# A change to a kernel

A Trainium2 kernel in Tile. Each change is traced through the code before it is run; then its result is given, and at the end why.

## The inputs

The reference program's inputs, by name, type and shape:

~~~text
L0_attn_x: float32 [8, 512, 256]
L0_attn_qkv_w: float32 [768, 256]
L0_attn_qkv_b: float32 [768]
L0_attn_w1w: float32 [64, 256]
L0_attn_w2w: float32 [64, 256]
L0_attn_r1w: float32 [64, 256]
L0_attn_r2w: float32 [64, 256]
L0_attn_memv_w: float32 [256, 256]
L0_attn_memv_b: float32 [256]
L0_attn_memg_w: float32 [16, 256]
L0_attn_memg_b: float32 [16]
L0_attn_mem_scale: float32 [16]
L0_attn_iter_mix: float32 []
L0_attn_out_w: float32 [256, 256]
L0_attn_out_b: float32 [256]
L0_attn_decay_logits: float32 [16]
L0_ffn_w1: float32 [4, 256, 1024]
L0_ffn_b1: float32 [4, 1024]
L0_ffn_w2: float32 [4, 1024, 256]
L0_ffn_b2: float32 [4, 256]
L0_ffn_wr: float32 [256, 4]
L0_ffn_br: float32 [4]
~~~

## The kernel

This version passes the check below. Parts that the changes do not touch are left out, as marked.

~~~python
from contextlib import ExitStack
import concourse.bass as bass
import concourse.tile as tile
from concourse import mybir
from concourse._compat import with_exitstack
from concourse.bass_types import dram_disjoint_views
from concourse.masks import make_identity
F32 = mybir.dt.float32
F32R = mybir.dt.float32r
BF16 = mybir.dt.bfloat16
I32 = mybir.dt.int32
AF = mybir.ActivationFunctionType
ALU = mybir.AluOpType
AX = mybir.AxisListType
PSUM = bass.MemoryType.PSUM
DRAM = bass.MemoryType.DRAM
P = 128
B, T, D, H, DH = 8, 512, 256, 16, 16
NC = T // P
KD = D // P
E, HID = 4, 1024
KH = HID // P
NL = 6
LN_EPS = 1e-5
BIG = 1e30
HUGE = 3e38
LEAST = -87.0
SCALE = DH**-0.5
NST = 4
ROW = 3 * DH
MAXROW = P - 2
VW = 32
GT = 256
ZONE = B * T + GT
G = 2 * B * T // GT + E - 1
IDLE = E * ZONE
RW = 264
R_GATE, R_ID = D, D + E
R_G, R_S, R_R, R_A, R_N = 0, 16, 32, 36, 37
L_W1, L_R1, L_W2, L_R2, L_G, L_U, L_N = 0, 96, 192, 288, 384, 400, 496
def f32(ap):
    return ap.bitcast(F32)
@with_exitstack
def tile_plucker_attention_moe(
# ... lines 45 to 64 left out
    dbg=None,
):
    nc = tc.nc
    ET = mybir.EngineType
    keep = ctx.enter_context(tc.tile_pool(name="keep", bufs=1))
    ident = keep.tile([P, P], F32, name="ident")
    make_identity(nc, ident)
    neghalf = keep.tile([P, NC], F32, name="neghalf")
# ... lines 73 to 81 left out
    with ExitStack() as sa:
        cons = sa.enter_context(tc.tile_pool(name="cons", bufs=1))
        sp_ = ExitStack()
        early = sp_.enter_context(tc.tile_pool(name="early", bufs=1, side="right"))
        px = sa.enter_context(tc.tile_pool(name="px", bufs=4))
        dr = sa.enter_context(tc.tile_pool(name="dr", bufs=2, space=DRAM))
        ps_mm = sa.enter_context(tc.tile_pool(name="ps_mm", bufs=3, space=PSUM))
        ps_s = sa.enter_context(tc.tile_pool(name="ps_s", bufs=2, space=PSUM))
        ps_t = sa.enter_context(tc.tile_pool(name="ps_t", bufs=2, space=PSUM))
# ... lines 91 to 93 left out
        xs = {}
        su = ExitStack()
        p1 = p2 = su.enter_context(tc.tile_pool(name="su", bufs=2, side="right"))
        def load_x(b):
            xs[b] = px.tile([P, NC, RW], F32, tag="x", name=f"x{b}")
# ... lines 99 to 103 left out
        def split_weight(src, n, name, eng, st=None, pool=early):
            if st is None:
                st = p2.tile([P, KD, 512], F32, tag="wst", name=f"{name}_st")
# ... lines 107 to 114 left out
        qkb_sb = early.tile([P, 4], F32, name="qkb_sb")
# ... lines 116 to 118 left out
        rowb = cons.tile([P, R_N], F32, name="rowb")
# ... lines 120 to 124 left out
        st = p2.tile([P, KD, 512], F32, tag="wst", name="wvm_st")
# ... lines 126 to 147 left out
        causal = cons.tile([P, T], BF16, name="causal")
# ... lines 149 to 160 left out
        before = cons.tile([P, P], F32, name="before")
# ... lines 162 to 172 left out
        ones_b = cons.tile([P, P], BF16, name="ones_b")
        nc.gpsimd.memset(ones_b, 1.0)
        lower = cons.tile([P, E, E], F32, name="lower")
# ... lines 176 to 178 left out
        qst = [cons.tile([P, 2, 2, T], F32R, name=f"qst{i}") for i in range(NST)]
        kst = [cons.tile([P, 2, T], F32R, name=f"kst{i}") for i in range(NST)]
# ... lines 181 to 205 left out
        cvec = cons.tile([P, D], F32, name="cvec")
# ... lines 207 to 215 left out
        al = cons.tile([P, 2], F32, name="al")
# ... lines 217 to 230 left out
        for i in range(2):
# ... lines 232 to 245 left out
            for c in range(NC):
                at = (i * NC + c) * H
# ... lines 248 to 251 left out
        def three(ps, lhs, rhs, more=False):
            n = 3 * KD
            i = 0
            for k in range(KD):
                for a, w in ((0, 0), (0, 1), (1, 0)):
                    nc.tensor.matmul(
                        ps, lhsT=lhs(a, k), rhs=rhs(w, k),
                        start=(i == 0), stop=(i == n - 1 and not more),
# ... lines 260 to 263 left out
        p2 = sa.enter_context(tc.tile_pool(name="p2", bufs=2))
        e1 = sp_.enter_context(tc.tile_pool(name="e1", bufs=1, side="right"))
        e2 = sp_.enter_context(tc.tile_pool(name="e2", bufs=2, side="right"))
        pm = sp_.enter_context(tc.tile_pool(name="pm", bufs=4, side="right"))
        po = sa.enter_context(tc.tile_pool(name="po", bufs=5))
        mems, scrs, xsps, vals = {}, {}, {}, {}
        def stack(b, g):
            at = (4 * b + g) % NST
            for r in range(2):
                rows_ = slice(64 * r, 64 * r + ROW)
                heads = slice(g % 2 * 4 + r, g % 2 * 4 + r + 3, 2)
                for dst, m in ((qst[at][rows_, :, r, :], g // 2), (kst[at][rows_], 2 + g // 2)):
# ... lines 276 to 281 stand in the diff
            for cc in range(NC // 2):
                tp = mm(f"xtp{b}_{cc}")
                for i in range(2):
                    for k in range(KD):
                        nc.tensor.transpose(
                            tp[:, k * 2 * P + i * P : k * 2 * P + (i + 1) * P],
                            xb[:, 2 * cc + i, k * P : (k + 1) * P], ident,
                        )
                def post(cc=cc, tp=tp):
# ... lines 291 to 299 stand in the diff
                    ps = mm(f"qk{b}_{m}")
                    three(
                        ps,
                        lambda a, k: wqk_s[a][:, k, m * P : (m + 1) * P],
                        lambda w, k: xsp[:, w, k, :],
# ... lines 305 to 325 stand in the diff
            pl = e1.tile([P, NC, L_N], F32, tag="pl", name=f"pl{b}")
            for c in range(NC):
                ps = mm(f"pl{b}_{c}")
                three(
                    ps[:, : L_N - L_R1],
                    lambda a, k: xsp[:, a, k, c * P : (c + 1) * P],
                    lambda w, k: wl_s[w][:, k, :],
                )
                def post(c=c, ps=ps):
                    nc.scalar.copy(pl[:, c, L_R1:], ps[:, : L_N - L_R1])
                    if c < NC - 1:
                        return
                    nc.gpsimd.memset(pl[0:1, 0, L_W1:L_R1], 0.0)
                    nc.sync.dma_start(
                        out=pl[1:P, :, L_W1:L_R1], in_=pl[0 : P - 1, :, L_U:]
                    )
                    nc.sync.dma_start(
# ... lines 343 to 351 stand in the diff
        def remember(b):
            pl = vals.pop((b, "pl"))
            a1 = pl[:, :, L_W1:L_W2].rearrange("p c (g n) -> p c g n", n=6)
            a2 = pl[:, :, L_W2:L_G].rearrange("p c (g n) -> p c g n", n=6)
            G = 2 * H
            t1 = e1.tile([P, NC, G, NL], F32, tag="t1", name=f"t1_{b}")
            t2 = e1.tile([P, NC, G, NL], F32, tag="t2", name=f"t2_{b}")
            wide = [P, NC, G, 3]
            pool = nc.gpsimd
# ... lines 361 to 366 stand in the diff
            yield
# ... lines 368 to 373 stand in the diff
            yield
# ... lines 375 to 380 stand in the diff
                    t1[:, :, H:, hi : hi + 3],
                    t2[:, :, H:, hi : hi + 3],
                    ALU.subtract,
                )
# ... lines 385 to 400 stand in the diff
            pool.tensor_tensor(
                sw, rn[:, 0, :].rearrange("p (c h) -> p c h", h=H), dec[:, 1], ALU.mult
            )
            both = [P, 2, NC, H, NL]
            lws_lrd = e1.tile(both, F32, tag="t1", name=f"lws_lrd{b}")
            lws, lrd = lws_lrd[:, 0], lws_lrd[:, 1]
            rdm_mix = e1.tile(both, F32, tag="t2", name=f"rdm_mix{b}")
            rdm, mix = rdm_mix[:, 0], rdm_mix[:, 1]
            pool.tensor_tensor(lws, lw, sw.unsqueeze(3).to_broadcast(full), ALU.mult)
            ous = {}
            def outer(c):
                ous[c] = ou = e2.tile([P, NO], F32, tag="ou", name=f"ou{b}_{c}")
                mat = [P, H, NL, NL]
                pool.tensor_tensor(
                    ou.rearrange("p (h i j) -> p h i j", h=H, i=NL),
                    lws[:, c].unsqueeze(3).to_broadcast(mat),
# ... lines 417 to 424 stand in the diff
            for c in range(NC):
                ou = ous.pop(c)
                for hf in range(2):
                    cols = slice(hf * (NO // 2), (hf + 1) * (NO // 2))
                    ps = mm(f"cum{b}_{c}_{hf}")
                    nc.tensor.matmul(
                        ps[:, : NO // 2], lhsT=before, rhs=ou[:, cols],
                        start=True, stop=(run is None),
                    )
                    if run is not None:
                        nc.tensor.matmul(
                            ps[:, : NO // 2], lhsT=ones, rhs=run[:, cols], start=False, stop=True
# ... lines 437 to 439 left out
                    if (c, hf) == (0, 1):
                        run = ou
                    if (c, hf) == (1, 0):
                        new = e1.tile([P, NO], F32, tag="run", name=f"run{b}")
                        pool.tensor_tensor(new, run, ou, ALU.add)
                    if (c, hf) == (1, 1):
                        run = new
                    if (c, hf) == (2, 1):
                        pool.tensor_tensor(run, run, ou, ALU.add)
                    def post(c=c, hf=hf, ps=ps):
                        pv = ps[:, : NO // 2].rearrange("p (h i j) -> p h i j", h=H // 2, i=NL)
                        hs = slice(hf * (H // 2), (hf + 1) * (H // 2))
                        nc.vector.tensor_tensor(
                            pv, pv,
                            lrd[:, c, hs, :].unsqueeze(2).to_broadcast([P, H // 2, NL, NL]),
                            ALU.mult,
                        )
# ... lines 457 to 488 stand in the diff
                nc.vector.scalar_tensor_tensor(
                    y, mems.pop((b, c)), gated[:, c : c + 1], y, ALU.mult, ALU.add
                )
                if c == 1:
                    yield
            yield
        def values(b):
            xsp = xsps.pop(b)
            vp = vps[b % 2]
            for c in range(NC):
                ps = mm(f"vm{b}_{c}")
                three(
                    ps,
                    lambda a, k: xsp[:, a, k, c * P : (c + 1) * P],
                    lambda w, k: wvm_s[w][:, k, :],
                    more=True,
                )
                nc.tensor.matmul(ps[:, D:], lhsT=one2, rhs=mbr, start=False, stop=True)
                def post(c=c, ps=ps):
                    nc.scalar.copy(
                        vp[:, c, :, 0:DH], ps[:, :D].rearrange("p (h d) -> p h d", d=DH)
# ... lines 510 to 515 stand in the diff
            at, p, r = (4 * b + h // 4) % NST, h % 4 // 2, h % 2
# ... lines 517 to 536 stand in the diff
                yield
# ... lines 538 to 562 stand in the diff
            at = (4 * b + g) % NST
            pts = {}
            def bank(i, heads):
                w = T if i < 2 else 2 * P
                if heads[0] == 0:
                    pts[i] = p2.tile([P, 4, w], F32, tag=f"pt{w}", name=f"pt{b}_{g}_{i}")
                st = ps_t.tile([P, T], F32, tag="t", name=f"st{b}_{g}_{i}_{heads[0]}")
# ... lines 570 to 581 stand in the diff
                    pts[i][:, heads[0] :: 2, :w][:, : len(heads)],
                    st.rearrange("p (j q) -> p j q", q=w),
                    AF.Exp, scale=SCALE,
                )
                if (i, heads) in ((0, (3,)), (1, (3,)), (2, (1, 3))):
                    for _, at0 in SHARE[i]:
                        diag = pts[i][:, :, at0 : at0 + P]
# ... lines 589 to 592 left out
            def sums(i):
                if i == 0:
                    outs[b, g, "ps"] = ps_o.tile([P, T], F32, tag="o", name=f"o{b}_{g}")
                o = outs[b, g, "ps"]
                for kc, at0 in SHARE[i]:
                    for j in range(4):
                        nc.tensor.matmul(
                            o[32 * j : 32 * j + VW, kc * P :],
                            lhsT=vps[b % 2][:, kc, 4 * g + j, :],
                            rhs=pts[i][:, j, at0 : at0 + T - kc * P],
                            start=(i == 0), stop=(i == 2),
                            tile_position=(0, 32 * j),
                        )
                if i == 2:
                    outs[b, g] = po.tile([P, T], F32, tag="oT", name=f"oT{b}_{g}")
                    nc.scalar.copy(outs[b, g], outs.pop((b, g, "ps")))
            return bank, sums
# ... lines 610 to 617 stand in the diff
                for g in range(4):
                    nc.tensor.transpose(
                        tp[:, g * P : (g + 1) * P], outs[b, g][:, c * P : (c + 1) * P], ident
                    )
                def after():
                    tv = tp.rearrange("p (h w) -> p h w", w=VW)
                    rr = p2.tile([P, H, 1], F32, tag="rr", name=f"rr{b}_{c}")
                    nc.vector.reciprocal(rr, tv[:, :, DH : DH + 1])
                    so[c] = p2.tile([P, D], F32, tag="so", name=f"so{b}_{c}")
                    nc.vector.tensor_tensor(
                        so[c].rearrange("p (h d) -> p h d", h=H), tv[:, :, :DH],
                        rr.to_broadcast([P, H, DH]), ALU.mult,
                    )
                return after
            def back(c):
                tp = mm(f"sotp{b}_{c}")
                for k in range(KD):
                    nc.tensor.transpose(
                        tp[:, k * P : (k + 1) * P], so[c][:, k * P : (k + 1) * P], ident
                    )
# ... lines 638 to 646 stand in the diff
                three(
                    ps[:, :D],
# ... lines 649 to 673 stand in the diff
            for c in range(NC):
                yield back(c)
                if c + 2 < NC:
                    yield turn(c + 2)
                if c > 0:
                    yield out_(c - 1)
            yield out_(NC - 1)
        def route(b):
            row = xs[b]
            y = row[:, :, :D]
# ... lines 684 to 694 left out
            for cc in range(NC // 2):
                if cc == 1:
                    lps = mm(f"lg{b}")
                    logits(0)
                tp = mm(f"x1tp{b}_{cc}")
                for i in range(2):
                    for k in range(KD):
                        nc.tensor.transpose(
                            tp[:, k * 2 * P + i * P : k * 2 * P + (i + 1) * P],
                            y[:, 2 * cc + i, k * P : (k + 1) * P], ident,
                        )
                def after(cc=cc, tp=tp):
                    x1T[cc] = p1.tile([P, KD, 2 * P], F32, tag="x1T", name=f"x1T{b}_{cc}")
                    nc.scalar.copy(x1T[cc], tp.rearrange("p (k t) -> p k t", k=KD))
                yield after
            nc.sync.dma_start(
                out=acc[b * T : (b + 1) * T, :].rearrange("(c p) d -> p c d", p=P), in_=y
            )
            logits(1)
# ... lines 714 to 760 stand in the diff
            nc.tensor.matmul(
# ... lines 762 to 771 stand in the diff
                nc.vector.tensor_tensor(
                    place, pps[:, : NC * E].rearrange("p (c e) -> p c e", e=E),
                    ends.unsqueeze(1).to_broadcast(few), ALU.add,
                )
                nc.vector.tensor_tensor(ends, pps[:, NC * E : n], ends, ALU.add)
                atf = p2.tile([P, 2, NC], F32, tag="atf", name=f"atf{b}")
                for k in range(2):
                    mine = p2.tile(few, F32, tag="mine", name=f"mine{b}_{k}")
                    nc.vector.scalar_tensor_tensor(
                        mine, rank, float(k), place, ALU.is_equal, ALU.mult
                    )
                    nc.vector.tensor_reduce(atf[:, k, :], mine, AX.X, ALU.add)
                nc.vector.tensor_copy(at, atf)
            yield places
            for c in range(NC):
                for k in range(2):
                    nc.gpsimd.indirect_dma_start(
                        out=ways[(b * NC + c) * 2 + k],
                        out_offset=bass.IndirectOffsetOnAxis(ap=at[:, k, c : c + 1], axis=0),
# ... lines 791 to 795 left out
        def expert_weights(pool, raws):
            w2r.append(pool.tile([P, E, 2, KH, D], F32R, name="w2r"))
            csum.append(pool.tile([P, D], F32, name="csum"))
# ... lines 799 to 803 left out
            got = {}
            def load(i):
                e, q = pieces[i]
                got[i] = raws.tile([P, n, D], F32, tag="raw", name=f"w2raw{e}_{q}")
# ... lines 808 to 815 left out
            for i, (e, q) in enumerate(pieces):
# ... lines 817 to 819 left out
                for k in range(n):
# ... lines 821 to 823 left out
                    else:
                        nc.vector.scalar_tensor_tensor(
                            part, raw[:, k, :], by, part, ALU.mult, ALU.add
                        )
                nc.vector.tensor_tensor(
                    w[:, e, 1, ms, :], raw, f32(w[:, e, 0, ms, :]), ALU.subtract
# ... lines 830 to 832 left out
                if i % 2:
                    yield
# ... lines 835 to 837 left out
                    ps[:, :D], lhsT=ones, rhs=parts[:, i, :], start=(i == 0), stop=False
                )
            nc.tensor.matmul(ps[:, :D], lhsT=ones[:E, :], rhs=bb, start=False, stop=True)
            def post():
                nc.vector.tensor_copy(cs, ps[:, :D])
            yield post
# ... lines 844 to 878 stand in the diff
        }
        def step(kind, b):
            if not 0 <= b < B:
                return
            if (kind, b) not in work:
# ... lines 884 to 890 stand in the diff
                if k in "XLVM":
                    step(k, b + 1)
# ... lines 893 to 906 stand in the diff
                        if k == "g":
# ... lines 908 to 921 stand in the diff
                q = s + LAG
                if h == 0 and b + 1 < B:
                    load_x(b + 1)
                if q % 4 == 0 and 8 <= q < 16 * B:
                    stack(q // 16, q % 16 // 4)
                if s == 16 * (B - 1) + 7:
                    sp_.close()
                    last = ctx.enter_context(
                        tc.tile_pool(name="last", bufs=1, side="right", reuse_waits="tile")
                    )
                    raws = sa.enter_context(
                        tc.tile_pool(name="raws", bufs=2, side="right", reuse_waits="tile")
                    )
                    work["W"] = expert_weights(last, raws)
                banks, sums = [], []
                w, i = divmod(s - LAG, 4)
                if 0 <= w < 4 * B:
                    if i == 0:
# ... lines 940 to 965 stand in the diff
        f1 = sb.enter_context(tc.tile_pool(name="f1", bufs=1, reuse_waits="tile"))
        f2 = sb.enter_context(tc.tile_pool(name="f2", bufs=2, reuse_waits="tile"))
        f3 = sb.enter_context(tc.tile_pool(name="f3", bufs=3, reuse_waits="tile"))
        f6 = sb.enter_context(tc.tile_pool(name="f6", bufs=6, reuse_waits="tile"))
        f8 = sb.enter_context(tc.tile_pool(name="f8", bufs=8, reuse_waits="tile"))
        ps_x = sb.enter_context(tc.tile_pool(name="ps_x", bufs=1, space=PSUM, reuse_waits="tile"))
# ... lines 972 to 976 left out
        steps = small([P, B * T // GT], "steps")
        stepi = small([P, B * T // GT], "stepi", I32)
        nc.gpsimd.iota(stepi, pattern=[[GT, B * T // GT]], base=0, channel_multiplier=0)
        nc.vector.tensor_copy(steps, stepi)
        gi = small([P, G], "gi", I32)
        nc.gpsimd.iota(gi, pattern=[[1, G]], base=0, channel_multiplier=0)
        gf = small([P, G], "gf")
# ... lines 984 to 986 left out
        TG = GT // P
# ... lines 988 to 998 left out
        for e in range(E):
            end = nc.values_load(
# ... lines 1001 to 1041 left out
        def fetch_rows(g):
# ... lines 1043 to 1045 left out
            at = nc.values_load(reg[0:1, 0, g : g + 1], engines=[ET.SP], min_val=0, max_val=IDLE)
# ... lines 1047 to 1063 left out
        def split(g, k):
            w1g, raw = group[g]["w1g"], group[g]["raw"][:, k, :]
            nc.scalar.copy(w1g[:, 0, k, :], raw)
            nc.vector.tensor_tensor(w1g[:, 1, k, :], raw, f32(w1g[:, 0, k, :]), ALU.subtract)
        def gather(g):
# ... lines 1069 to 1074 left out
            mine = f2.tile([P, TG, E], F32, tag="mine", name=f"mine{g}")
# ... lines 1076 to 1082 left out
        def turn(g):
            xg = group[g]["xg"]
            tp = ps_x.tile([P, KD, GT], F32, tag="x", name=f"xt{g}")
# ... lines 1086 to 1090 left out
            xsp = f2.tile([P, 2, KD, GT], F32R, tag="xsp", name=f"xgs{g}")
# ... lines 1092 to 1128 left out
            gr["ps", c] = ps = ps_y.tile([P, D], F32, tag="y", name=f"y{g}_{c}")
# ... lines 1130 to 1147 left out
        def finish(g):
# ... lines 1149 to 1154 left out
            st = f2.tile([P, TG, 6], F32, tag="st", name=f"st{g}")
            mv = f2.tile([P, TG, 2], F32, tag="mv", name=f"mv{g}")
# ... lines 1157 to 1160 left out
            ve = f2.tile([P, TG], F32, tag="ve", name=f"ve{g}")
            nc.vector.tensor_scalar(ve, mv[:, :, 1], LN_EPS, None, ALU.add)
            rstd = f2.tile([P, TG], F32, tag="rstd", name=f"rstd{g}")
# ... lines 1164 to 1170 left out
            first = list(ended)
# ... lines 1172 to 1274 left out
def kernel(**inputs):
# ... lines 1276 to 1279 left out
    for name, v in arrays_of(inputs).items():
        feeds[f"in_{name}"] = v
        dt = mybir.dt.from_np(v.dtype)
        args.append(nc.dram_tensor(f"in_{name}", v.shape, dt, kind="ExternalInput").ap())
    args.append(nc.dram_tensor("out_y", (B * T + GT, D), F32, kind="ExternalOutput").ap())
# ... lines 1285 to 1288 left out
~~~

## The check

Each version is built for the chip and then run in the instruction-level simulator with its race detector on. The run must end, and the outputs must be finite and agree with the reference within bounds. A version can fail by a data race, a semaphore race, a deadlock, NaN or inf, wrong values, a read of memory that it has not written, or a refusal by the build. The simulator fills memory that was never written with NaN and refuses most reads of bytes that still belong to an earlier tile. Tile gives a tile its slot at its first write; tiles of one tag take their slots in the order in which the code first writes them, while other ready work may be reordered; a deadlock over slots is found when the kernel is built.

## Change 1, to the kernel above

~~~diff
--- before.py
+++ after.py
@@ -276,6 +276,22 @@
                     nc.sync.dma_start(
                         out=f32(dst), in_=scrs[b, m][heads].rearrange("p k t -> k p t")
                     )
+        pending = []
+        def later(f, n=1):
+            pending.append([n, f])
+        def settle():
+            now = [p for p in pending if p[0] <= 1]
+            pending[:] = [[p[0] - 1, p[1]] for p in pending if p[0] > 1]
+            for _, f in now:
+                more = f()
+                if callable(more):
+                    later(more)
+        def chain(fs, n=1):
+            def one(i):
+                fs[i]()
+                if i + 1 < len(fs):
+                    later(lambda: one(i + 1), n)
+            later(lambda: one(0), n)
         def project(b):
             xb = xs[b][:, :, :D]
             xsp = xsps[b] = e1.tile([P, 2, KD, T], F32R, tag="xsp", name=f"xsp{b}")
@@ -291,9 +307,11 @@
                     cols = slice(cc * 2 * P, (cc + 1) * 2 * P)
                     tpv = tp.rearrange("p (k t) -> p k t", k=KD)
                     nc.scalar.copy(xsp[:, 0, :, cols], tpv)
-                    nc.vector.tensor_tensor(
-                        xsp[:, 1, :, cols], tpv, f32(xsp[:, 0, :, cols]), ALU.subtract
-                    )
+                    def rest():
+                        nc.vector.tensor_tensor(
+                            xsp[:, 1, :, cols], tpv, f32(xsp[:, 0, :, cols]), ALU.subtract
+                        )
+                    return rest
                 yield post
             for half in range(2):
                 for m in (half, 2 + half):
@@ -305,21 +323,21 @@
                     )
                     def post(m=m, ps=ps):
                         sp = e2.tile([P, 2, T], F32R, tag="qksp", name=f"qksp{b}_{m}")
-                        nc.scalar.activation(
-                            sp[:, 0, :], ps, AF.Identity, bias=qkb_sb[:, m : m + 1]
+                        bias = qkb_sb[:, m : m + 1]
+                        nc.scalar.activation(sp[:, 0, :], ps, AF.Identity, bias=bias)
+                        nc.scalar.activation(f32(sp[:, 1, :]), ps, AF.Identity, bias=bias)
+                        scr = scrs[b, m] = dr.tile(
+                            [8, ROW, T], F32, tag=f"scr{m}", name=f"scr{b}_{m}"
                         )
-                        nc.vector.scalar_tensor_tensor(
-                            sp[:, 1, :], ps, qkb_sb[:, m : m + 1], f32(sp[:, 0, :]),
-                            ALU.add, ALU.subtract,
-                        )
-                        scr = dr.tile([8, ROW, T], F32, tag=f"scr{m}", name=f"scr{b}_{m}")
-                        for i, a in enumerate((0, 0, 1) if m < 2 else (0, 1, 0)):
-                            nc.sync.dma_start(
-                                out=scr[:, i * DH : (i + 1) * DH, :], in_=f32(sp[:, a, :])
+                        def rest():
+                            nc.gpsimd.tensor_tensor(
+                                sp[:, 1, :], f32(sp[:, 1, :]), f32(sp[:, 0, :]), ALU.subtract
                             )
-                        scrs[b, m] = scr
-                        c = (m % 2) * 2 + m // 2
-                        nc.gpsimd.tensor_tensor(xb[:, c, :], xb[:, c, :], cvec, ALU.add)
+                            for i, a in enumerate((0, 0, 1) if m < 2 else (0, 1, 0)):
+                                nc.sync.dma_start(
+                                    out=scr[:, i * DH : (i + 1) * DH, :], in_=f32(sp[:, a, :])
+                                )
+                        return rest
                     yield post
         def lines(b):
             xsp = xsps[b]
@@ -343,9 +361,12 @@
                         out=pl[0:1, 1:NC, L_W1:L_R1], in_=pl[P - 1 : P, 0 : NC - 1, L_U:]
                     )
                     arg = vals[b, "arg"] = e2.tile([P, 2, NC, H], F32, tag="arg", name=f"arg{b}")
-                    nc.vector.tensor_tensor(
-                        arg[:, 1], pl[:, :, L_G:L_U],
-                        rowb[:, R_G : R_G + H].unsqueeze(1).to_broadcast([P, NC, H]), ALU.add,
+                    later(
+                        lambda: nc.vector.tensor_tensor(
+                            arg[:, 1], pl[:, :, L_G:L_U],
+                            rowb[:, R_G : R_G + H].unsqueeze(1).to_broadcast([P, NC, H]), ALU.add,
+                        ),
+                        2,
                     )
                 vals[b, "pl"] = pl
                 yield post
@@ -361,6 +382,7 @@
             pool.tensor_tensor(
                 t1[:, :, :, 0:3], a1[:, :, :, 0:1].to_broadcast(wide), a2[:, :, :, 1:4], ALU.mult
             )
+            yield
             pool.tensor_tensor(
                 t1[:, :, :, 3:6], a1[:, :, :, 2:5], a2[:, :, :, 3:6], ALU.mult
             )
@@ -368,6 +390,7 @@
             pool.tensor_tensor(
                 t2[:, :, :, 0:3], a1[:, :, :, 1:4], a2[:, :, :, 0:1].to_broadcast(wide), ALU.mult
             )
+            yield
             pool.tensor_tensor(
                 t2[:, :, :, 3:6], a1[:, :, :, 3:6], a2[:, :, :, 2:5], ALU.mult
             )
@@ -375,6 +398,7 @@
             lw = e1.tile([P, NC, H, NL], F32, tag="lw", name=f"lw{b}")
             lr = e1.tile([P, NC, H, NL], F32, tag="lr", name=f"lr{b}")
             pool.tensor_tensor(lw, t1[:, :, :H, :], t2[:, :, :H, :], ALU.subtract)
+            yield
             for lo, hi in ((0, 3), (3, 0)):
                 pool.tensor_tensor(
                     lr[:, :, :, lo : lo + 3],
@@ -385,16 +409,19 @@
             yield
             rn = e1.tile([P, 2, NC * H], F32, tag="rn", name=f"rn{b}")
             NO = H * NL * NL
+            sqs = []
             for i, ln in enumerate((lw, lr)):
-                sq = e2.tile([P, NO], F32, tag="ou", name=f"sq{b}_{i}")
-                sq = sq[:, : NC * H * NL].rearrange("p (c h n) -> p c h n", c=NC, h=H)
-                nc.scalar.square(sq, ln)
-                nc.vector.tensor_reduce(
-                    rn[:, i, :], sq.rearrange("p c h n -> p (c h) n"), AX.X, ALU.add
-                )
-            yield
-            nc.vector.tensor_scalar(rn, rn, 1e-24, None, ALU.max)
-            nc.vector.reciprocal(rn, rn)
+                sq = e2.tile([P, NO], F32, tag="ou", name=f"sq{b}_{i}")[:, : NC * H * NL]
+                sqs.append(sq.rearrange("p (c n) -> p c n", n=NL))
+                nc.scalar.square(sq.rearrange("p (c h n) -> p c h n", c=NC, h=H), ln)
+            chain(
+                [
+                    lambda: nc.vector.tensor_reduce(rn[:, 0, :], sqs[0], AX.X, ALU.add),
+                    lambda: nc.vector.tensor_reduce(rn[:, 1, :], sqs[1], AX.X, ALU.add),
+                    lambda: nc.vector.tensor_scalar(rn, rn, 1e-24, None, ALU.max),
+                    lambda: nc.vector.reciprocal(rn, rn),
+                ]
+            )
             yield
             full = [P, NC, H, NL]
             sw = e1.tile([P, NC, H], F32, tag="sw", name=f"sw{b}")
@@ -417,8 +444,8 @@
                     lw[:, c].unsqueeze(2).to_broadcast(mat),
                     ALU.mult,
                 )
+            yield
             outer(0)
-            yield
             pool.tensor_tensor(lrd, lr, dec[:, 0].unsqueeze(3).to_broadcast(full), ALU.mult)
             yield
             run = None
@@ -457,32 +484,43 @@
                         nc.vector.tensor_reduce(rdm[:, c, hs, :], pv, AX.X, ALU.add)
                     yield post
             flat = "p c h n -> p (c h n)"
-            nc.vector.tensor_scalar(mix, lr, al[:, 1:2], None, ALU.mult)
-            nc.vector.scalar_tensor_tensor(
-                mix.rearrange(flat), rdm.rearrange(flat), al[:, 0:1], mix.rearrange(flat),
-                ALU.mult, ALU.add,
-            )
-            pool.tensor_tensor(mix, mix, rdm, ALU.mult)
-            yield
             arg = vals.pop((b, "arg"))
             score = arg[:, 0].rearrange("p c h -> p (c h)")
-            nc.vector.tensor_reduce(score, mix.rearrange("p c h n -> p (c h) n"), AX.X, ALU.add)
-            nc.vector.tensor_tensor(score, score, rn[:, 1, :], ALU.mult)
             each = [P, NC, H]
-            nc.vector.tensor_tensor(
-                arg[:, 0], arg[:, 0],
-                rowb[:, R_S : R_S + H].unsqueeze(1).to_broadcast(each), ALU.mult,
-            )
-            nc.vector.tensor_scalar(arg, arg, LEAST, None, ALU.max)
-            nc.scalar.activation(arg, arg, AF.Exp, scale=-1.0)
-            yield
-            nc.vector.tensor_scalar(arg, arg, 1.0, None, ALU.add)
             sg = e1.tile(each, F32, tag="sg", name=f"sg{b}")
-            nc.vector.tensor_tensor(sg, arg[:, 0], arg[:, 1], ALU.mult)
-            nc.vector.reciprocal(sg, sg)
             gated = e2.tile([P, NC], F32, tag="gated", name=f"gated{b}")
-            nc.vector.tensor_reduce(gated, sg, AX.X, ALU.add)
-            nc.vector.tensor_scalar(gated, gated, 1.0 / H, None, ALU.mult)
+            nc.vector.tensor_scalar(mix, lr, al[:, 1:2], None, ALU.mult)
+            chain(
+                [
+                    lambda: nc.vector.scalar_tensor_tensor(
+                        mix.rearrange(flat), rdm.rearrange(flat), al[:, 0:1], mix.rearrange(flat),
+                        ALU.mult, ALU.add,
+                    ),
+                    lambda: pool.tensor_tensor(mix, mix, rdm, ALU.mult),
+                ]
+            )
+            yield
+            chain(
+                [
+                    lambda: nc.vector.tensor_reduce(
+                        score, mix.rearrange("p c h n -> p (c h) n"), AX.X, ALU.add
+                    ),
+                    lambda: nc.vector.tensor_tensor(score, score, rn[:, 1, :], ALU.mult),
+                    lambda: nc.vector.tensor_tensor(
+                        arg[:, 0], arg[:, 0],
+                        rowb[:, R_S : R_S + H].unsqueeze(1).to_broadcast(each), ALU.mult,
+                    ),
+                    lambda: nc.vector.tensor_scalar(arg, arg, LEAST, None, ALU.max),
+                    lambda: None,
+                    lambda: nc.scalar.activation(arg, arg, AF.Exp, scale=-1.0),
+                    lambda: None,
+                    lambda: nc.vector.tensor_scalar(arg, arg, 1.0, None, ALU.add),
+                    lambda: nc.vector.tensor_tensor(sg, arg[:, 0], arg[:, 1], ALU.mult),
+                    lambda: nc.vector.reciprocal(sg, sg),
+                    lambda: nc.vector.tensor_reduce(gated, sg, AX.X, ALU.add),
+                    lambda: nc.vector.tensor_scalar(gated, gated, 1.0 / H, None, ALU.mult),
+                ]
+            )
             yield
             for c in range(NC):
                 y = xs[b][:, c, :D]
@@ -510,6 +548,8 @@
                     )
                     mems[b, c] = pm.tile([P, D], F32, tag="mem", name=f"mem{b}_{c}")
                     nc.scalar.copy(mems[b, c], ps[:, D:])
+                    at = xs[b][:, c, :D]
+                    nc.gpsimd.tensor_tensor(at, at, cvec, ALU.add)
                 yield post
         lows = {}
         def scores(b, h):
@@ -517,20 +557,21 @@
             if h % 4 == 0:
                 lows[b, h // 4] = p2.tile([P, 4, NC], F32, tag="low", name=f"low{b}_{h // 4}")
             low = lows[b, h // 4]
-            for blocks in (((0, 2 * P), (1, 2 * P)), ((2, 3 * P),), ((3, T),)):
+            for blocks in (((0, 0), (1, P)), ((2, 0),), ((3, 0),)):
                 ps = ps_s.tile([P, T], F32, tag="s", name=f"s{b}_{h}_{blocks[0][0]}")
-                for i, (c, w) in enumerate(blocks):
+                for c, at0 in blocks:
+                    n = (c + 1) * P
                     nc.tensor.matmul(
-                        ps[:, i * w : (i + 1) * w],
+                        ps[:, at0 : at0 + n],
                         lhsT=qst[at][:MAXROW, p, r, c * P : (c + 1) * P],
-                        rhs=kst[at][:MAXROW, p, :w],
+                        rhs=kst[at][:MAXROW, p, :n],
                         start=True, stop=True,
                     )
-                for i, (c, w) in enumerate(blocks):
+                for c, at0 in blocks:
                     n = (c + 1) * P
                     junk = p2.tile([P, T], BF16, tag="junk", name=f"junk{b}_{h}_{c}")
                     nc.vector.tensor_tensor_reduce(
-                        out=junk[:, :n], in0=ps[:, i * w : i * w + n], in1=causal[:, T - n :],
+                        out=junk[:, :n], in0=ps[:, at0 : at0 + n], in1=causal[:, T - n :],
                         scale=-1.0, scalar=HUGE, op0=ALU.add, op1=ALU.min,
                         accum_out=low[:, h % 4, c : c + 1],
                     )
@@ -538,25 +579,23 @@
         def greatest(b, g):
             at = (4 * b + g) % NST
             low = lows.pop((b, g))
-            ls = p2.tile([P, 4, 2, NC], F32R, tag="ls", name=f"ls{b}_{g}")
-            nc.vector.tensor_copy(ls[:, :, 0, :], low)
-            nc.vector.tensor_tensor(ls[:, :, 1, :], low, f32(ls[:, :, 0, :]), ALU.subtract)
+            ls = p2.tile([P, 2, 4, NC], F32R, tag="ls", name=f"ls{b}_{g}")
+            nc.vector.tensor_copy(ls[:, 0], low)
+            nc.vector.tensor_tensor(ls[:, 1], low, f32(ls[:, 0]), ALU.subtract)
             yield
             tp = mm(f"lst{b}_{g}")
             nc.tensor.transpose(
-                tp[:32, :P], f32(ls).rearrange("p h s c -> p (h s c)"), ident
+                tp[:32, :P], f32(ls).rearrange("p s h c -> p (s h c)"), ident
             )
             def post():
                 lt = p2.tile([32, P], F32R, tag="lt", name=f"lt{b}_{g}")
                 nc.scalar.copy(lt, tp[:32, :P])
-                for j in range(4):
-                    nc.sync.dma_start(
-                        out=f32(qst[at][MAXROW:, j // 2, j % 2, :]),
-                        in_=f32(lt[8 * j : 8 * j + 8, :]),
-                    )
+                nc.sync.dma_start(
+                    out=f32(qst[at][MAXROW:]).rearrange("s i j t -> s (i j t)"), in_=f32(lt)
+                )
             yield post
         outs = {}
-        SHARE = (((0, 0),), ((3, 3 * P), (1, 0)), ((2, 0),))
+        SHARE = (((0, 0),), ((1, 0), (3, 3 * P)), ((2, 0),))
         BANKS = [(i, heads) for i in range(2) for heads in ((0,), (1,), (2,), (3,))]
         BANKS += [(2, (0, 2)), (2, (1, 3))]
         def weigh(b, g):
@@ -570,12 +609,11 @@
                 for k, j in enumerate(heads):
                     for kc, at0 in SHARE[i]:
                         p, r = j // 2, j % 2
-                        n = max(T - kc * P, 2 * P)
-                        end = k * w + at0 + T - kc * P
+                        first = k * w + at0
                         nc.tensor.matmul(
-                            st[:, end - n : end],
+                            st[:, first : first + T - kc * P],
                             lhsT=kst[at][:, p, kc * P : (kc + 1) * P],
-                            rhs=qst[at][:, p, r, T - n :],
+                            rhs=qst[at][:, p, r, kc * P :],
                             start=True, stop=True,
                         )
                 nc.scalar.activation(
@@ -610,8 +648,7 @@
         def post(b):
             row = xs[b]
             y = row[:, :, :D]
-            st = p2.tile([P, NC, 6], F32, tag="ln_st", name=f"ln_st{b}")
-            mv = p2.tile([P, NC, 2], F32, tag="ln_mv", name=f"ln_mv{b}")
+            mv = p2.tile([P, 3, NC], F32, tag="ln_mv", name=f"ln_mv{b}")
             so, ss = {}, {}
             def turn(c):
                 tp = mm(f"otp{b}_{c}")
@@ -638,9 +675,11 @@
                 def after():
                     ss[c] = p2.tile([P, 2, D], F32R, tag="ss", name=f"ss{b}_{c}")
                     nc.scalar.copy(ss[c][:, 0, :], tp[:, :D])
-                    nc.vector.tensor_tensor(
-                        ss[c][:, 1, :], tp[:, :D], f32(ss[c][:, 0, :]), ALU.subtract
-                    )
+                    def rest():
+                        nc.vector.tensor_tensor(
+                            ss[c][:, 1, :], tp[:, :D], f32(ss[c][:, 0, :]), ALU.subtract
+                        )
+                    return rest
                 return after
             def out_(c):
                 ps = mm(f"op{b}_{c}")
@@ -649,25 +688,41 @@
                     lambda a, k: ss[c][:, a, k * P : (k + 1) * P],
                     lambda w, k: wo_s[w][:, k, :],
                 )
+                two = slice(c - 1, c + 1)
                 def after():
-                    nc.vector.tensor_tensor(y[:, c, :], ps[:, :D], y[:, c, :], ALU.add)
-                    nc.vector.bn_stats(st[:, c, :], y[:, c, :])
-                    nc.vector.bn_aggr(mv[:, c, :], st[:, c, :])
-                    return norm if c % 2 else None
-                def norm():
-                    two = slice(c - 1, c + 1)
-                    ve = p2.tile([P, 2], F32, tag="ln_ve", name=f"ln_ve{b}_{c}")
-                    nc.vector.tensor_scalar(ve, mv[:, two, 1], LN_EPS, None, ALU.add)
-                    rstd = p2.tile([P, 2], F32, tag="ln_rstd", name=f"ln_rstd{b}_{c}")
-                    nc.gpsimd.tensor_tensor(rstd, ve, neghalf[:, :2], ALU.pow)
-                    def apply():
-                        for i in range(2):
-                            at = y[:, c - 1 + i, :]
-                            nc.vector.tensor_scalar(
-                                at, at, mv[:, c - 1 + i, 0:1], rstd[:, i : i + 1],
-                                ALU.subtract, ALU.mult,
-                            )
-                    return apply
+                    nc.vector.tensor_tensor_reduce(
+                        out=y[:, c, :], in0=ps[:, :D], in1=y[:, c, :], scale=1.0, scalar=0.0,
+                        op0=ALU.add, op1=ALU.add, accum_out=mv[:, 0, c : c + 1],
+                    )
+                    later(mean, 2) if c % 2 else None
+                def mean():
+                    nc.vector.tensor_scalar(mv[:, 0, two], mv[:, 0, two], -1.0 / D, None, ALU.mult)
+                    later(squares, 2)
+                def squares():
+                    for i in (c - 1, c):
+                        sq = p2.tile([P, D], BF16, tag="sq", name=f"sqy{b}_{i}")
+                        nc.scalar.activation(
+                            sq, y[:, i, :], AF.Square, bias=mv[:, 0, i : i + 1],
+                            accum_out=mv[:, 1, i : i + 1],
+                        )
+                    later(scale, 2)
+                def scale():
+                    nc.vector.tensor_scalar(
+                        mv[:, 1, two], mv[:, 1, two], 1.0 / D, LN_EPS, ALU.mult, ALU.add
+                    )
+                    later(power, 2)
+                def power():
+                    nc.gpsimd.tensor_tensor(mv[:, 1, two], mv[:, 1, two], neghalf[:, :2], ALU.pow)
+                    later(shift, 2)
+                def shift():
+                    nc.vector.tensor_tensor(mv[:, 2, two], mv[:, 0, two], mv[:, 1, two], ALU.mult)
+                    later(apply, 2)
+                def apply():
+                    for i in (c - 1, c):
+                        nc.scalar.activation(
+                            y[:, i, :], y[:, i, :], AF.Identity,
+                            bias=mv[:, 2, i : i + 1], scale=mv[:, 1, i : i + 1],
+                        )
                 return after
             yield turn(0)
             yield turn(1)
@@ -714,47 +769,53 @@
             few = [P, NC, E]
             rank = p2.tile(few, F32, tag="rank", name=f"rank{b}")
             sel = p2.tile([P, NC + 1, E], BF16, tag="sel", name=f"sel{b}")
-            cum = p2.tile([P, NC + 1, E], BF16, tag="cum", name=f"cum{b}")
+            lg = p2.tile(few, F32, tag="lg", name=f"lg{b}")
+            pair = [P, NC, E, E]
+            gt = p2.tile(pair, F32, tag="gt", name=f"gt{b}")
+            eq = p2.tile(pair, F32, tag="eq", name=f"eq{b}")
+            top = p2.tile([P, NC], F32, tag="top", name=f"top{b}")
+            mine, other = lg.unsqueeze(3).to_broadcast(pair), lg.unsqueeze(2).to_broadcast(pair)
             def choose():
-                lg = p2.tile(few, F32, tag="lg", name=f"lg{b}")
                 nc.vector.tensor_tensor(
                     lg, lps[:, : NC * E].rearrange("p (c e) -> p c e", e=E),
                     rowb[:, R_R : R_R + E].unsqueeze(1).to_broadcast(few), ALU.add,
                 )
-                pair = [P, NC, E, E]
-                mine, other = lg.unsqueeze(3).to_broadcast(pair), lg.unsqueeze(2).to_broadcast(pair)
-                gt = p2.tile(pair, F32, tag="gt", name=f"gt{b}")
-                eq = p2.tile(pair, F32, tag="eq", name=f"eq{b}")
-                nc.vector.tensor_tensor(gt, other, mine, ALU.is_gt)
-                nc.vector.tensor_tensor(eq, other, mine, ALU.is_equal)
-                nc.vector.tensor_tensor(
-                    eq, eq, lower.unsqueeze(1).to_broadcast(pair), ALU.mult
-                )
-                nc.vector.tensor_tensor(gt, gt, eq, ALU.add)
-                nc.vector.tensor_reduce(rank, gt, AX.X, ALU.add)
-                nc.vector.tensor_scalar(sel[:, :NC, :], rank, 1.5, None, ALU.is_lt)
                 nc.vector.memset(sel[:, NC, :], 0.0)
-                nc.vector.memset(cum[:, 0, :], 0.0)
-                for c in range(NC):
-                    nc.vector.tensor_tensor(cum[:, c + 1, :], cum[:, c, :], sel[:, c, :], ALU.add)
-                top = p2.tile([P, NC], F32, tag="top", name=f"top{b}")
-                nc.vector.tensor_reduce(top, lg, AX.X, ALU.max)
-                nc.vector.tensor_tensor(lg, lg, top.unsqueeze(2).to_broadcast(few), ALU.subtract)
-                nc.scalar.activation(lg, lg, AF.Exp)
                 nc.gpsimd.memset(row[:, :, R_ID + 1 :], 0.0)
                 nc.gpsimd.iota(
                     row[:, :, R_ID : R_ID + 1].bitcast(I32), pattern=[[P, NC], [0, 1]],
                     base=b * T, channel_multiplier=1,
                 )
-                def gates():
-                    nc.vector.tensor_tensor(lg, lg, sel[:, :NC, :], ALU.mult)
-                    nc.vector.tensor_reduce(top, lg, AX.X, ALU.add)
-                    nc.vector.reciprocal(top, top)
-                    got = row[:, :, R_GATE : R_GATE + E]
-                    nc.vector.tensor_tensor(got, lg, top.unsqueeze(2).to_broadcast(few), ALU.mult)
-                    if dbg is not None:
-                        nc.sync.dma_start(out=dbg[b], in_=got)
+                return choose2
+            def choose2():
+                nc.vector.tensor_tensor(gt, other, mine, ALU.is_gt)
+                nc.vector.tensor_tensor(eq, other, mine, ALU.is_equal)
+                nc.vector.tensor_reduce(top, lg, AX.X, ALU.max)
+                return choose3
+            def choose3():
+                nc.vector.tensor_tensor(
+                    eq, eq, lower.unsqueeze(1).to_broadcast(pair), ALU.mult
+                )
+                nc.vector.tensor_tensor(lg, lg, top.unsqueeze(2).to_broadcast(few), ALU.subtract)
+                return choose4
+            def choose4():
+                nc.scalar.activation(lg, lg, AF.Exp)
+                nc.vector.tensor_tensor(gt, gt, eq, ALU.add)
+                return choose5
+            def choose5():
+                nc.vector.tensor_reduce(rank, gt, AX.X, ALU.add)
+                nc.vector.tensor_scalar(sel[:, :NC, :], rank, 1.5, None, ALU.is_lt)
                 return gates
+            def gates():
+                nc.vector.tensor_tensor(lg, lg, sel[:, :NC, :], ALU.mult)
+                nc.vector.tensor_reduce(top, lg, AX.X, ALU.add)
+                return gates2
+            def gates2():
+                nc.vector.reciprocal(top, top)
+                got = row[:, :, R_GATE : R_GATE + E]
+                nc.vector.tensor_tensor(got, lg, top.unsqueeze(2).to_broadcast(few), ALU.mult)
+                if dbg is not None:
+                    nc.sync.dma_start(out=dbg[b], in_=got)
             yield choose
             pps = mm(f"place{b}")
             n = (NC + 1) * E
@@ -762,10 +823,12 @@
                 pps[:, :n], lhsT=before_b, rhs=sel.rearrange("p c e -> p (c e)"),
                 start=True, stop=False,
             )
-            nc.tensor.matmul(
-                pps[:, :n], lhsT=ones_b, rhs=cum.rearrange("p c e -> p (c e)"),
-                start=False, stop=True,
-            )
+            for c in range(NC):
+                nc.tensor.matmul(
+                    pps[:, (c + 1) * E : n].rearrange("p (c e) -> p c e", e=E),
+                    lhsT=ones_b, rhs=sel[:, c : c + 1, :].to_broadcast([P, NC - c, E]),
+                    start=False, stop=(c == NC - 1),
+                )
             at = p2.tile([P, 2, NC], I32, tag="at", name=f"at{b}")
             def places():
                 place = p2.tile(few, F32, tag="place", name=f"place{b}")
@@ -844,35 +907,27 @@
         LAG = 6
         END = 16 * B + LAG + 4
         PLAN = """
-            gX G,m r
-            X m r,r
-            X,m r r
-            X,m r r
-            gX,m G r,m
-            X r,m L
-            L,m L,m L
-            L,m O OW
-            gV GO OW
-            VM OW OW
-            V,M OW O
-            V,M OW OW
-            gO,M G OW,M
-            MW R MW
-            MW R MW
-            M R,W M
+            gX m G,R
+            X m m
+            L,R m r
+            m L,r X
+            g,m L,r X,G
+            L X,r -
+            X m,r M
+            m,r M V,W
+            g,O,M O G,V,W,M
+            O O,M O,r,W
+            O,M V,W O
+            O,M O O,W
+            g,M O,r G,O,W
+            M V,W M
+            M R M,W
+            M,W - R,W
         """
         PLAN = [
-            [[k for k in place if k != ","] for place in line.split()]
+            [[k for k in place if k not in ",-"] for place in line.split()]
             for line in PLAN.strip().splitlines()
         ]
-        pending = []
-        def settle():
-            now = list(pending)
-            pending.clear()
-            for f in now:
-                more = f()
-                if more is not None:
-                    pending.append(more)
         work = {}
         made = {
             "X": project, "L": lines, "V": values, "M": remember, "O": post, "R": route
@@ -884,7 +939,7 @@
                 work[kind, b] = made[kind](b)
             f = next(work[kind, b], None)
             if f is not None:
-                pending.append(f)
+                later(f)
         def aux(names, b, h):
             settle()
             for k in names:
@@ -893,14 +948,14 @@
                 elif k == "m":
                     step("M", b)
                 elif k in "OR":
-                    step(k, b - 1)
+                    step(k, b - (2 if k == "R" and h < 8 else 1))
                 elif k == "r":
                     step("R", b - 2)
                 elif k == "W":
                     if "W" in work:
                         f = next(work["W"], None)
                         if f is not None:
-                            pending.append(f)
+                            later(f)
                 elif k in "gG":
                     q = 4 * b + h // 4 - 1
                     if 0 <= q < 4 * B:
@@ -908,14 +963,13 @@
                             work["G", q] = greatest(q // 4, q % 4)
                         f = next(work["G", q])
                         if f is not None:
-                            pending.append(f)
+                            later(f)
         with tc.manual_schedule(engines={ET.PE, ET.Activation, ET.DVE, ET.Pool}):
-            for k in "X,X,X,X,L,L,L,L,X,X,V,V,V,V,M,M,M,M,M,M,M,M,M,M,M".split(","):
-                aux(k, -1, 0)
-                if k == "X" and (0, 2) in scrs and (0, 0) not in work:
-                    work[0, 0] = True
+            for k in "X X - L X L X L L S X X V V M M V M M V M M M - - - - M M M M M M".split():
+                if k == "S":
                     stack(0, 0)
                     stack(0, 1)
+                aux(k.strip("-S"), -1, 0)
             turns = {}
             for s in range(END):
                 b, h = divmod(s, 16)
@@ -940,26 +994,25 @@
                         turns[w] = weigh(w // 4, w % 4)
                     for bank in BANKS[(0, 3, 6, 8)[i] : (3, 6, 8, 10)[i]]:
                         banks.append((turns[w][0], bank))
-                    if i == 2:
+                    if i == 3:
                         sums.append((turns[w][1], 0))
-                    if i == 3:
-                        sums.append((turns[w][1], 1))
-                if i == 0 and 0 <= w - 1 < 4 * B:
-                    sums.append((turns.pop(w - 1)[1], 2))
+                if i < 2 and 0 <= w - 1 < 4 * B:
+                    sums.append((turns[w - 1][1], 1 + i))
                 tri = scores(b, h) if b < B else iter(())
                 for j in range(3):
+                    settle()
                     if j < len(banks):
                         banks[j][0](*banks[j][1])
                     next(tri, None)
-                    if j == 2 and i != 0 or j == 0 and i == 0:
+                    if j == 1:
                         for f, a in sums:
                             f(a)
                     aux(PLAN[h][j], b, h)
             settle()
             for k in "W" * 20:
                 aux(k, B, 0)
-            for k in "OOOOOOOOOOOO......RRRR...RRRRRRRR":
-                aux(k.replace(".", ""), B, 0)
+            for k in "rOOOOOOO..............RRR......R.RRRRRRRR":
+                aux(k.replace(".", ""), B, 15)
             settle()
     w2r, csum = w2r[0], csum[0]
     with ExitStack() as sb:
~~~

### Trace

**Step 1. Hunks in order.**
- `later`, `settle`, `chain` replace the old pending list.
- `project`: the residual subtract moves into `rest`; `qksp` low half goes through ScalarE and Pool; the `cvec` add leaves.
- `lines`: the `arg[:, 1]` add is delayed by 2.
- `remember`: more yields; `rn`, `mix`, `score`, `gated` become chains.
- `values`: gains the `cvec` add.
- `scores`, `weigh`: narrower column ranges in banks `s`, `t`; `SHARE[1]` reordered.
- `greatest`: `ls` becomes `[P, 2, 4, NC]`, one DMA.
- `post`: `ln_mv` `[P, 3, NC]`, new tag `sq`, delayed LayerNorm.
- `route`: `choose` is split; `cum` becomes broadcast matmuls.
- `PLAN`, prologue, tail and `sums` timing change; `settle()` runs before each place and inside `aux`.

**Step 2. Prologue.** Tokens: X0 X1 -2 L3 X4 L5 X6 L7 L8 S9. Is `xsp` whole before use? X1's post runs at 2 and its `rest` at L3's settle, before `lines(0)` emits. X6 is m=2: post at L7, `rest` with its DMAs at L8, then `stack(0, 0)` and `stack(0, 1)`, which need only m=0 and 2. For each DMA the wait comes from Tile's tracking of `scr`. The m=1, 3 writes follow well before s=2, where q=8 stacks group 2.

**Step 3. Count of `remember`.** Yields: 1-4 for t1/t2, 5 lw, 6 lr, 7 squares, 8 sw/lws, 9 outer/lrd, 10-17 cums, 18 mix, 19 score, 20 and 21 memory adds. The prologue holds 13 M; `m` stands at 0.1, 1.1, 1.2, 2.1, 3.0, 4.0, 6.1, 7.0, eight, total 21. In a block, `M` also occurs 13 times, from 6.2 to 15.0.

**Step 4. Do the chains finish before their readers?** M7 queues four ops; M8 reads `rn[:, 0, :]`. In the prologue four dashes settle four times. In the loop M7 is at 11.0 and M8 at 12.0: six settles. M18 at 3.0 precedes M19 at 4.0 by six settles, and its chain needs two. M19 queues twelve; M20 at 6.1 is seven places later, fourteen settles, so `gated` is written at 6.0. All readers follow their writers.

**Step 5. `cvec` and `xb`.** The x transposes (0.0, 1.0) precede V (7.2 onward); all V posts of b precede M20 of b. `mems`, four slots: V(b+1)'s first post is at 8.0, after `mems` of b is read at 6.1 and 7.0. The Pool add and subtract touch SBUF only, legal where the Trainium skill's "PSUM" page forbids Pool access to PSUM.

**Step 6. Attention.** Scores write columns 0:128 and 128:384, then 384, then 512; each reduction reads exactly its columns. Weigh: i=1 writes 0:384 and 384:512, i=2 writes 256 twice, so Exp reads no unwritten column. Each score matmul is a single closed group, so a later start clearing bank bits loses nothing. The output: i=0 writes all 512 columns with start, i=1 adds kc 1 and 3, i=2 adds kc 2. `sums(0)` comes at i=3, `sums(1)` at the next i=0, `sums(2)` at the next i=1. Slot pt512 for the next `pts[0]` needs `sums(0)`, emitted; the next `pts[1]` starts at i=1, after `sums(1)`. The last group ends at s=135, under END=138. `outs` of g=3 is made at row 7 place 1; O starts at row 8. `vps` of that parity is rewritten at 8.0, later still.

**Step 7. `greatest`.** Rows of `lt` are 16s+4h+c; the destination row s is flat (i, j, t) with h=2i+j and t=128c+p. Both sides hold 4096 elements in equal order. G posts at row 5.0 (and likewise); weigh starts at row 6.

**Step 8. LayerNorm.** The score code fixes the form as (in0+in1)*scale, so `y` is the sum and `mv` row 0 its total. Then -mean, squares with that bias, variance plus eps, power, -mean*rstd, apply: algebra agrees. Delays: after at settle 1, apply at 13. out1 is at 11.1 (place 34), apply at 41; R1 is place 43. out3 at 38, apply at 45; R2 at 47. The tail has 14 dots, apply on the 13th. In the tail back3, out2, out3 give exactly two settles, enough for `rest` before out3.

**Step 9. Route.** R3 at 0.2 (place 2); `choose5` runs at the first settle of place 5, `gates` next, `gates2` in place 6, where R4 reads `sel`. `places` runs in place 7, R5 in place 8. In the tail six dots separate R3 and R4, and one dot R4 and R5. Broadcast matmul c writes (NC-c)*E columns from (c+1)*E, the same prefix sums. `sel[:, NC, :]` is zeroed in `choose`.

**Step 10. `mm`, three banks.** `lps` lives from 15.2 to place 3. Is a fourth tile demanded meanwhile? Held beside it: x1tp, then X at 0.0, a cum at 0.1, lst at 0.2, each released by the settles between places. The maximum is two or three. Elsewhere 8.2 holds G and V, 2.0 L and place. In the prologue xtp0 and xtp1 make two. No cycle.

**Step 11. Early close.** `sp_.close()` runs at s=119, row 7 of b=7, yet M21 is at 7.0 of that row: it reads `mems` (pm) and `gated` (e2) after the close. Old M20 ended at 6.1, so this is new. Does anything write those bytes first? `expert_weights` is a generator whose body starts at the first W, place 7.2, two places after M21. Its pools carry `reuse_waits="tile"`. Printed order is thus reads, then new first writes. Whether the builder tolerates an access to a closed pool's tile, or counts it in the reuse wait, is not printed, and the Trainium skill does not say.

**Step 12. x slots and space.** x(b+1) takes the slot of x(b-3), whose route ends at 12.1 of block b-1. `sq` adds 1 KiB per partition, while `ln_st` and `cum` leave; the total cannot be formed.

**Step 13. Weighing.** Every deferred write was found ahead of its reader. The riskiest new access is M21's read of `mems` and `gated` after the close; what closes it is `work["W"] = expert_weights(last, raws)`, lazy until 7.2. A pass is forecast, with real doubt on that point; a failure would most likely be a refusal or stale bytes there.

Verdict before the run: it passes the check (chance of passing: 60 in 100).

### Result

The version passed the check.

## Why change 1 passed

A near version produced NaN or inf:

~~~text
NonfiniteError: rdm_mix0_486 has 48316 nonfinite elements, 98.29915364583334%
~~~

From that version to this one:

~~~diff
--- before.py
+++ after.py
@@ -966,5 +966,5 @@
                             later(f)
         with tc.manual_schedule(engines={ET.PE, ET.Activation, ET.DVE, ET.Pool}):
-            for k in "X X - L X L X L L S X X V V M M V M M V M M M M M M M M M".split():
+            for k in "X X - L X L X L L S X X V V M M V M M V M M M - - - - M M M M M M".split():
                 if k == "S":
                     stack(0, 0)
@@ -1012,5 +1012,5 @@
             for k in "W" * 20:
                 aux(k, B, 0)
-            for k in "OOOOOOOOOOOO........RRR.......R.RRRRRRRR":
+            for k in "rOOOOOOO..............RRR......R.RRRRRRRR":
                 aux(k.replace(".", ""), B, 15)
             settle()
~~~

The easiest place to break is the deferred norm chain in `remember`. `M7` queues four links: two `tensor_reduce`, the `ALU.max` clamp and `nc.vector.reciprocal(rn, rn)`. `chain` releases one per `settle()`. `M8` builds `sw` from `rn[:, 0, :]`, so all four must be emitted first; Tile orders a read only after writes already in the program.

In the prologue `aux` settles once per token. The line `V M M M - - - - M` gives four empty tokens, so the reciprocal is emitted before `M8`. In the loop `M7` is at 11.0 and `M8` at 12.0, with six settles between.

The near version had `V M M M M`. One settle precedes `M8`, so `sw` took the raw sum of squares; `ALU.max` and the reciprocal came only at `M10` and `M11`. `lws`, `ou` and the `cum` sums then carry an unnormalised factor into `rdm` and `mix`. The message names `rdm_mix0`, batch 0, the batch whose `M7` and `M8` lie in the prologue. Its percentage gives 49152 elements, one half of the tile. Every input was written, so overflow is likely; the message does not name the instruction, and the weights' and decays' magnitudes are not printed. The ordering rule comes from the code.

On a chip. No chip run of this version is shown, and a pass in the simulator leaves that open.

The trace in hindsight. Step 4 decided it: it counted the settles between the queued norm chain and its reader, and named "four dashes settle four times". Its six and fourteen settles recount correctly. It did not spell out that `M8`'s own settle comes on top of the four dashes.

Step 11 rested on unprinted builder behaviour for the reads at 7.0 after `sp_.close()`; the pass settles that for the build and the simulator only. Step 12's unformed space total is settled too: the build found room. Step 10's "two or three" live `mm` tiles was partly an estimate; no deadlock was found. Steps 9 and 12 leaned on the left-out parts of `route`.

To carry over. When straight-line operations become a chain released one link per scheduling step, count the releases between queueing and the first reader separately for the prologue and the steady loop, since a reader emitted early silently takes the intermediate value.
